# DLRM tower: an eighth table read by one-hot matmul, offsets computed on ScalarE, and a new interleaving of transposes, products and layer-1 slices

A Trainium2 kernel in raw Bass, reviewed for correctness before it was run.

## The reference

~~~python
import numpy as np
import jax
import jax.numpy as jnp
def _softmax(x, axis=-1):
    return jax.nn.softmax(x, axis=axis)
def _gelu(x):
    return jax.nn.gelu(x, approximate=True)
def _silu(x):
    return jax.nn.silu(x)
def _sigmoid(x):
    return jax.nn.sigmoid(x)
def _layernorm(x, axis=-1, eps=1e-05):
    m = jnp.mean(x, axis=axis, keepdims=True)
    v = jnp.var(x, axis=axis, keepdims=True)
    return (x - m) / jnp.sqrt(v + eps)
def _scatter_add(tgt, idx, src, axis=0):
    return tgt.at[idx].add(src)
def _segment_sum(src, seg, n):
    return jax.ops.segment_sum(src, seg, n)
kernel_name = 'mk_dlrm_tower_d1_rec_r8_c52220'
def setup_inputs(seed: int=0):
    np.random.seed(seed)
    _w = jnp.asarray
    def _rec_inputs():
        import jax
        import jax.numpy as jnp
        _tk = jax.random.key(seed)
        ids = jnp.stack([jax.random.randint(jax.random.fold_in(_tk, 200 + f), (512,), 0, v, jnp.int32) for f, v in enumerate([1000, 1000, 1250, 125000, 12500, 12500, 1000, 1000, 12500, 12500, 12500, 12500, 12500, 1250, 12500, 1250, 12500, 1250, 1000, 1000, 1000, 1000, 1000, 1000, 1000, 1000])], axis=1)
        tbl_0 = 0.05 * jax.random.normal(jax.random.fold_in(_tk, 500 + 0), (1000, 128), jnp.float32)
        tbl_1 = 0.05 * jax.random.normal(jax.random.fold_in(_tk, 500 + 1), (1000, 128), jnp.float32)
        tbl_2 = 0.05 * jax.random.normal(jax.random.fold_in(_tk, 500 + 2), (1250, 128), jnp.float32)
        tbl_3 = 0.05 * jax.random.normal(jax.random.fold_in(_tk, 500 + 3), (125000, 128), jnp.float32)
        tbl_4 = 0.05 * jax.random.normal(jax.random.fold_in(_tk, 500 + 4), (12500, 128), jnp.float32)
        tbl_5 = 0.05 * jax.random.normal(jax.random.fold_in(_tk, 500 + 5), (12500, 128), jnp.float32)
        tbl_6 = 0.05 * jax.random.normal(jax.random.fold_in(_tk, 500 + 6), (1000, 128), jnp.float32)
        tbl_7 = 0.05 * jax.random.normal(jax.random.fold_in(_tk, 500 + 7), (1000, 128), jnp.float32)
        tbl_8 = 0.05 * jax.random.normal(jax.random.fold_in(_tk, 500 + 8), (12500, 128), jnp.float32)
        tbl_9 = 0.05 * jax.random.normal(jax.random.fold_in(_tk, 500 + 9), (12500, 128), jnp.float32)
        tbl_10 = 0.05 * jax.random.normal(jax.random.fold_in(_tk, 500 + 10), (12500, 128), jnp.float32)
        tbl_11 = 0.05 * jax.random.normal(jax.random.fold_in(_tk, 500 + 11), (12500, 128), jnp.float32)
        tbl_12 = 0.05 * jax.random.normal(jax.random.fold_in(_tk, 500 + 12), (12500, 128), jnp.float32)
        tbl_13 = 0.05 * jax.random.normal(jax.random.fold_in(_tk, 500 + 13), (1250, 128), jnp.float32)
        tbl_14 = 0.05 * jax.random.normal(jax.random.fold_in(_tk, 500 + 14), (12500, 128), jnp.float32)
        tbl_15 = 0.05 * jax.random.normal(jax.random.fold_in(_tk, 500 + 15), (1250, 128), jnp.float32)
        tbl_16 = 0.05 * jax.random.normal(jax.random.fold_in(_tk, 500 + 16), (12500, 128), jnp.float32)
        tbl_17 = 0.05 * jax.random.normal(jax.random.fold_in(_tk, 500 + 17), (1250, 128), jnp.float32)
        tbl_18 = 0.05 * jax.random.normal(jax.random.fold_in(_tk, 500 + 18), (1000, 128), jnp.float32)
        tbl_19 = 0.05 * jax.random.normal(jax.random.fold_in(_tk, 500 + 19), (1000, 128), jnp.float32)
        tbl_20 = 0.05 * jax.random.normal(jax.random.fold_in(_tk, 500 + 20), (1000, 128), jnp.float32)
        tbl_21 = 0.05 * jax.random.normal(jax.random.fold_in(_tk, 500 + 21), (1000, 128), jnp.float32)
        tbl_22 = 0.05 * jax.random.normal(jax.random.fold_in(_tk, 500 + 22), (1000, 128), jnp.float32)
        tbl_23 = 0.05 * jax.random.normal(jax.random.fold_in(_tk, 500 + 23), (1000, 128), jnp.float32)
        tbl_24 = 0.05 * jax.random.normal(jax.random.fold_in(_tk, 500 + 24), (1000, 128), jnp.float32)
        tbl_25 = 0.05 * jax.random.normal(jax.random.fold_in(_tk, 500 + 25), (1000, 128), jnp.float32)
        _rk = jax.random.fold_in(_tk, 7)
        r_dense_proj = -0.000520686 + 1.00062 * jax.random.normal(jax.random.fold_in(_rk, 101), (512, 128), jnp.float32)
        W_top1 = 0.0405887 * jax.random.normal(jax.random.fold_in(_tk, 801), (607, 512), jnp.float32)
        W_top2 = 0.0441942 * jax.random.normal(jax.random.fold_in(_tk, 802), (512, 256), jnp.float32)
        W_top3 = 0.0625 * jax.random.normal(jax.random.fold_in(_tk, 803), (256, 1), jnp.float32)
        b_top1 = jnp.zeros((512,), jnp.float32)
        b_top2 = jnp.zeros((256,), jnp.float32)
        return (r_dense_proj, ids, tbl_0, tbl_1, tbl_2, tbl_3, tbl_4, tbl_5, tbl_6, tbl_7, tbl_8, tbl_9, tbl_10, tbl_11, tbl_12, tbl_13, tbl_14, tbl_15, tbl_16, tbl_17, tbl_18, tbl_19, tbl_20, tbl_21, tbl_22, tbl_23, tbl_24, tbl_25, W_top1, b_top1, W_top2, b_top2, W_top3)
    r_dense_proj, ids, tbl_0, tbl_1, tbl_2, tbl_3, tbl_4, tbl_5, tbl_6, tbl_7, tbl_8, tbl_9, tbl_10, tbl_11, tbl_12, tbl_13, tbl_14, tbl_15, tbl_16, tbl_17, tbl_18, tbl_19, tbl_20, tbl_21, tbl_22, tbl_23, tbl_24, tbl_25, W_top1, b_top1, W_top2, b_top2, W_top3 = _rec_inputs()
    def _L0_rec_setup():
        import jax, jax.numpy as jnp
        import numpy as np
        key = jax.random.key(seed)
        k1, k2 = jax.random.split(key)
        B, N_SPARSE, D = (2048, 26, 128)
        dense_proj = jax.random.normal(k1, (B, D), dtype=jnp.float32)
        sparse_embs = jax.random.normal(k2, (B, N_SPARSE, D), dtype=jnp.float32)
        return {'dense_proj': dense_proj, 'sparse_embs': sparse_embs}
    _L0_rec_all = _L0_rec_setup()
    _L0_rec_in = {k: v for k, v in _L0_rec_all.items() if k in ()}
    del _L0_rec_all
    return {'r_dense_proj': r_dense_proj, 'ids': ids, 'tbl_0': tbl_0, 'tbl_1': tbl_1, 'tbl_2': tbl_2, 'tbl_3': tbl_3, 'tbl_4': tbl_4, 'tbl_5': tbl_5, 'tbl_6': tbl_6, 'tbl_7': tbl_7, 'tbl_8': tbl_8, 'tbl_9': tbl_9, 'tbl_10': tbl_10, 'tbl_11': tbl_11, 'tbl_12': tbl_12, 'tbl_13': tbl_13, 'tbl_14': tbl_14, 'tbl_15': tbl_15, 'tbl_16': tbl_16, 'tbl_17': tbl_17, 'tbl_18': tbl_18, 'tbl_19': tbl_19, 'tbl_20': tbl_20, 'tbl_21': tbl_21, 'tbl_22': tbl_22, 'tbl_23': tbl_23, 'tbl_24': tbl_24, 'tbl_25': tbl_25, 'W_top1': W_top1, 'b_top1': b_top1, 'W_top2': W_top2, 'b_top2': b_top2, 'W_top3': W_top3}
def reference(r_dense_proj, ids, tbl_0, tbl_1, tbl_2, tbl_3, tbl_4, tbl_5, tbl_6, tbl_7, tbl_8, tbl_9, tbl_10, tbl_11, tbl_12, tbl_13, tbl_14, tbl_15, tbl_16, tbl_17, tbl_18, tbl_19, tbl_20, tbl_21, tbl_22, tbl_23, tbl_24, tbl_25, W_top1, b_top1, W_top2, b_top2, W_top3):
    import jax
    import jax.numpy as jnp
    def _L0_rec_ref(dense_proj, sparse_embs):
        import jax, jax.numpy as jnp
        import numpy as np
        all_vecs = jnp.concatenate([dense_proj[:, None, :], sparse_embs], axis=1)
        n = all_vecs.shape[1]
        interactions = jnp.einsum('bnd,bmd->bnm', all_vecs, all_vecs)
        rows, cols = np.triu_indices(n, k=1)
        interact_flat = interactions[:, rows, cols]
        return jnp.concatenate([dense_proj, interact_flat], axis=1)
    e = jnp.stack([tbl_0[ids[:, 0]], tbl_1[ids[:, 1]], tbl_2[ids[:, 2]], tbl_3[ids[:, 3]], tbl_4[ids[:, 4]], tbl_5[ids[:, 5]], tbl_6[ids[:, 6]], tbl_7[ids[:, 7]], tbl_8[ids[:, 8]], tbl_9[ids[:, 9]], tbl_10[ids[:, 10]], tbl_11[ids[:, 11]], tbl_12[ids[:, 12]], tbl_13[ids[:, 13]], tbl_14[ids[:, 14]], tbl_15[ids[:, 15]], tbl_16[ids[:, 16]], tbl_17[ids[:, 17]], tbl_18[ids[:, 18]], tbl_19[ids[:, 19]], tbl_20[ids[:, 20]], tbl_21[ids[:, 21]], tbl_22[ids[:, 22]], tbl_23[ids[:, 23]], tbl_24[ids[:, 24]], tbl_25[ids[:, 25]]], axis=1)
    z = _L0_rec_ref(r_dense_proj, e)
    z = z.reshape(z.shape[0], -1)
    h = jnp.concatenate([z, r_dense_proj], axis=1)
    h = jnp.maximum(h @ W_top1 + b_top1, 0.0)
    h = jnp.maximum(h @ W_top2 + b_top2, 0.0)
    y = h @ W_top3
    return y
_drawn_inputs = setup_inputs
def setup_inputs(seed=0):
    import zlib
    import numpy as np
    out = dict(_drawn_inputs(seed))
    spreads = {'b_top1': (0.0, 0.1), 'b_top2': (0.0, 0.1)}
    factors = {}
    for name, (base, spread) in spreads.items():
        noise = np.random.default_rng([zlib.crc32(name.encode()), seed]).standard_normal(out[name].shape)
        drawn = base * np.exp(spread * noise) if base else spread * noise
        out[name] = jnp.asarray(drawn.astype(out[name].dtype))
    for name, factor in factors.items():
        out[name] = (out[name] * factor).astype(out[name].dtype)
    return out
~~~

## The kernel before

This version passed the check below.

~~~python
import concourse.bass as bass
from concourse import mybir
from contextlib import ExitStack
BATCH = 512
DIM = 128
TABLES = 26
VECS = TABLES + 1
TILE = 128
TILES = BATCH // TILE
HALF = TILE // 2
HID1 = 512
HID2 = 256
S1 = HID1 // 128
S2 = HID2 // 128
QUADS = 4
PER_QUAD = HALF // QUADS
CHUNKS = 5
PREFIX = [1, 6, 11, 16]
CUT = [5, 10, 15, 20]
SUFFIX = [22, 17, 0, 5]
PICKED = 7
PICK_ROWS = 1000
PER_PART = 8
PICK_PARTS = PICK_ROWS // PER_PART
PIECE = PER_PART // 2
GATHERED = TABLES - PICKED
GROUPS = [(f, min(4, GATHERED - f)) for f in range(0, GATHERED, 4)]
NG = len(GROUPS)
BATCHES = [(0, 256), (256, 128), (384, 128)]
def build_dlrm(nc, a, y_out):
    fp32 = mybir.dt.float32
    fp32r = mybir.dt.float32r
    fp16 = mybir.dt.float16
    i32 = mybir.dt.int32
    ALU = mybir.AluOpType
    ACT = mybir.ActivationFunctionType
    ctx = ExitStack()
    with ctx:
        def sb(name, shape, dt=fp32):
            return ctx.enter_context(nc.sbuf_tensor(name, shape, dt))
        def bank(name):
            return ctx.enter_context(nc.psum_tensor(name, [128, 512], fp32))
        def sem(name):
            return ctx.enter_context(nc.semaphore(name))
        ids = sb("ids", [128, TILES, GATHERED], i32)
        rows = [sb(f"rows{i}", [128, GATHERED, DIM]) for i in range(2)]
        vecs = sb("vecs", [128, BATCH, VECS])
        dense = sb("dense", [128, BATCH])
        pairs = sb("pairs", [128, CHUNKS, BATCH])
        w1 = sb("w1", [128, CHUNKS, HID1])
        w1_dense = sb("w1_dense", [128, HID1])
        w1_dense2 = sb("w1_dense2", [128, 2, HID1])
        w2 = sb("w2", [128, S1, HID2])
        w3 = sb("w3", [128, S2])
        b1 = sb("b1", [128, S1])
        b2 = sb("b2", [128, S2])
        identity = sb("identity", [128, 128])
        h1 = sb("h1", [128, S1, 256])
        h2 = sb("h2", [128, S2, 256])
        y = sb("y", [1, BATCH])
        first_row = sb("first_row", [PICK_PARTS, 1])
        pick_ids = [sb(f"pick_ids{i}", [PICK_PARTS, BATCH], i32) for i in range(2)]
        offset = [sb(f"offset{i}", [PICK_PARTS, BATCH], fp16) for i in range(2)]
        table = [sb(f"table{i}", [PICK_PARTS, PER_PART, DIM]) for i in range(2)]
        table_hi = [sb(f"table_hi{i}", [PICK_PARTS, PER_PART, DIM], fp32r) for i in range(2)]
        table_lo = [sb(f"table_lo{i}", [PICK_PARTS, PER_PART, DIM], fp32r) for i in range(2)]
        onehot = [sb(f"onehot{i}", [PICK_PARTS, PIECE, BATCH], fp32r) for i in range(2)]
        turned = [bank(f"turned{i}") for i in range(2)]
        gram = [bank(f"gram{i}") for i in range(2)]
        shared = [bank(f"shared{i}") for i in range(2)]
        h2_sum = bank("h2_sum")
        y_sum = bank("y_sum")
        ids_in = sem("ids_in")
        first_in = sem("first_in")
        dense_in = sem("dense_in")
        w1_in = sem("w1_in")
        w1d_in = sem("w1d_in")
        w2_in = sem("w2_in")
        small_in = sem("small_in")
        pick_ids_in = [sem(f"pick_ids_in{i}") for i in range(2)]
        table_in = [sem(f"table_in{i}") for i in range(2)]
        rows_in = [[sem(f"rows_in{i}_{g}") for g in range(NG)] for i in range(2)]
        ident_zero = sem("ident_zero")
        ident_ready = sem("ident_ready")
        pairs_zero = sem("pairs_zero")
        w1_dense_ready = sem("w1_dense_ready")
        dense_placed = sem("dense_placed")
        table_hi_ready = sem("table_hi_ready")
        table_lo_ready = sem("table_lo_ready")
        offset_ready = sem("offset_ready")
        onehot_ready = sem("onehot_ready")
        piece_used = sem("piece_used")
        picked_placed = sem("picked_placed")
        turned_ready = sem("turned_ready")
        turned_placed = sem("turned_placed")
        gram_ready = sem("gram_ready")
        suffix_act = sem("suffix_act")
        suffix_dve = sem("suffix_dve")
        pairs_act = sem("pairs_act")
        pairs_dve = sem("pairs_dve")
        h1_sum_ready = sem("h1_sum_ready")
        h1_ready = sem("h1_ready")
        h2_sum_ready = sem("h2_sum_ready")
        h2_ready = sem("h2_ready")
        y_sum_ready = sem("y_sum_ready")
        y_ready = sem("y_ready")
        y_stored = sem("y_stored")
        block = ctx.enter_context(nc.Block())
        def load_pick_ids(eng, u):
            if u >= 2:
                eng.wait_ge(offset_ready, u - 1)
            eng.dma_start(pick_ids[u % 2][:, :], a["pick_ids"][u:u + 1, :].to_broadcast([PICK_PARTS, BATCH])
                          ).then_inc(pick_ids_in[u % 2], 16)
        def load_table(eng, u):
            if u >= 2:
                eng.wait_ge(table_hi_ready, u - 1)
                eng.wait_ge(table_lo_ready, u - 1)
            eng.dma_start(table[u % 2][:, :, :],
                          a[f"tbl_{GATHERED + u}"].rearrange("(p r) d -> p r d", r=PER_PART)
                          ).then_inc(table_in[u % 2], 16)
        @block.sync
        def _(sp):
            sp.dma_start(ids[:, :, :], a["ids"]).then_inc(ids_in, 16)
            load_table(sp, 0)
            load_pick_ids(sp, 1)
            load_table(sp, 1)
            sp.dma_start(dense[:, :], a["dense_t"]).then_inc(dense_in, 16)
            sp.dma_start(w1_dense2[:, :, :], a["w1_dense"]).then_inc(w1d_in, 16)
            sp.dma_start(b1[:, :], a["b1"]).then_inc(small_in, 16)
            sp.dma_start(b2[:, :], a["b2"]).then_inc(small_in, 16)
            sp.dma_start(w3[:, :], a["w3"]).then_inc(small_in, 16)
            sp.dma_start(w1[:, :, :], a["w1_pairs"]).then_inc(w1_in, 16)
            for u in range(2, PICKED):
                load_pick_ids(sp, u)
                load_table(sp, u)
            sp.dma_start(w2[:, :, :], a["w2"]).then_inc(w2_in, 16)
            sp.wait_ge(y_ready, len(BATCHES))
            sp.dma_start(y_out, y[:, :]).then_inc(y_stored, 16)
            sp.wait_ge(y_stored, 16)
        @block.gpsimd
        def _(pool):
            nc.gpsimd.memset(identity[:, :], 0.0).then_inc(ident_zero, 1)
            pool.wait_ge(ident_zero, 1)
            nc.gpsimd.affine_select(out=identity[:, :], in_=identity[:, :], compare_op=ALU.not_equal,
                                    fill=1.0, base=0, pattern=[[-1, 128]],
                                    channel_multiplier=1).then_inc(ident_ready, 1)
            pool.wait_ge(ids_in, 16)
            for t in range(TILES):
                for g, (f0, n) in enumerate(GROUPS):
                    if t >= 2:
                        pool.wait_ge(turned_ready, NG * (t - 2) + g + 1)
                    for f in range(f0, f0 + n):
                        pool.indirect_dma_start(
                            rows[t % 2][:, f, :], None, a[f"tbl_{f}"],
                            bass.IndirectOffsetOnAxis(ids[:, t, f:f + 1], 0)).then_inc(rows_in[t % 2][g], 16)
        @block.tensor
        def _(pe):
            def pick(u):
                if u >= 2:
                    pe.wait_ge(picked_placed, u - 1)
                for half in range(2):
                    for part in range(2):
                        if half == 0 and part == 0:
                            pe.wait_ge(table_hi_ready, u + 1)
                        if half == 0 and part == 1:
                            pe.wait_ge(table_lo_ready, u + 1)
                        side = (table_hi, table_lo)[part][u % 2]
                        for k in range(PIECE):
                            c = half * PIECE + k
                            if part == 0:
                                pe.wait_ge(onehot_ready, PER_PART * u + c + 1)
                            last = nc.tensor.matmul(shared[u % 2][:, :], side[:, c, :], onehot[half][:, k, :],
                                                    start=c == 0 and part == 0,
                                                    stop=c == PER_PART - 1 and part == 1)
                    last.then_inc(piece_used, 1)
            def turn(t, g):
                k = t * NG + g
                f0, n = GROUPS[g]
                pe.wait_ge(rows_in[t % 2][g], 16 * n * (t // 2 + 1))
                if k >= 2:
                    pe.wait_ge(turned_placed, k - 1)
                for u in range(n):
                    last = nc.tensor.transpose(turned[k % 2][:, u * 128:(u + 1) * 128],
                                               rows[t % 2][:, f0 + u, :], identity[:, :])
                last.then_inc(turned_ready, 1)
            def products(t, half):
                if half == 0:
                    pe.wait_ge(turned_placed, NG * (t + 1))
                if t == 0 and half == 0:
                    pe.wait_ge(dense_placed, 1)
                    pe.wait_ge(picked_placed, PICKED)
                if t >= 1:
                    pe.wait_ge(pairs_act, 2 * t + half - 1)
                    pe.wait_ge(pairs_dve, 2 * t + half - 1)
                for i in range(PER_QUAD):
                    for j in range(QUADS):
                        x = vecs[:, t * TILE + half * HALF + PER_QUAD * j + i, :]
                        last = nc.tensor.matmul(gram[half][32 * j:32 * j + VECS, i * VECS:(i + 1) * VECS],
                                                x, x, start=True, stop=True)
                last.then_inc(gram_ready, 1)
            def layer1(b):
                b0, n = BATCHES[b]
                cols = slice(b0, b0 + n)
                if b == 0:
                    pe.wait_ge(dense_in, 16)
                    pe.wait_ge(w1_in, 16)
                    pe.wait_ge(w1_dense_ready, 1)
                for s in range(S1):
                    if s >= 2:
                        pe.wait_ge(h1_ready, S1 * b + s - 1)
                    o = slice(s * 128, (s + 1) * 128)
                    out = shared[s % 2][:, (s // 2) * n:(s // 2) * n + n]
                    nc.tensor.matmul(out, w1_dense[:, o], dense[:, cols], start=True, stop=False)
                    if s == 0:
                        pe.wait_ge(pairs_act, (b0 + n) // HALF)
                        pe.wait_ge(pairs_dve, (b0 + n) // HALF)
                    for c in range(CHUNKS):
                        last = nc.tensor.matmul(out, w1[:, c, o], pairs[:, c, cols],
                                                start=False, stop=c == CHUNKS - 1)
                    last.then_inc(h1_sum_ready, 1)
            def layer2(b):
                n = BATCHES[b][1]
                if b == 0:
                    pe.wait_ge(w2_in, 16)
                else:
                    pe.wait_ge(h2_ready, b)
                for o in range(S2):
                    for s in range(S1):
                        if o == 0:
                            pe.wait_ge(h1_ready, S1 * b + s + 1)
                        last = nc.tensor.matmul(h2_sum[:, o * n:(o + 1) * n],
                                                w2[:, s, o * 128:(o + 1) * 128], h1[:, s, 0:n],
                                                start=s == 0, stop=s == S1 - 1)
                last.then_inc(h2_sum_ready, 1)
            def layer3(b):
                n = BATCHES[b][1]
                if b == 0:
                    pe.wait_ge(small_in, 48)
                else:
                    pe.wait_ge(y_ready, b)
                pe.wait_ge(h2_ready, b + 1)
                for o in range(S2):
                    last = nc.tensor.matmul(y_sum[0:1, 0:n], w3[:, o:o + 1], h2[:, o, 0:n],
                                            start=o == 0, stop=o == S2 - 1)
                last.then_inc(y_sum_ready, 1)
            pick(0)
            pe.wait_ge(ident_ready, 1)
            pick(1)
            for g in range(NG):
                turn(0, g)
                pick(g + 2)
            for g in range(3):
                turn(1, g)
            products(0, 0)
            turn(1, 3)
            products(0, 1)
            turn(1, 4)
            products(1, 0)
            products(1, 1)
            turn(2, 0)
            turn(2, 1)
            layer1(0)
            turn(2, 2)
            layer2(0)
            turn(2, 3)
            layer3(0)
            turn(2, 4)
            products(2, 0)
            products(2, 1)
            turn(3, 0)
            turn(3, 1)
            layer1(1)
            turn(3, 2)
            turn(3, 3)
            turn(3, 4)
            products(3, 0)
            products(3, 1)
            layer2(1)
            layer3(1)
            layer1(2)
            layer2(2)
            layer3(2)
        def place_pairs(eng, copy, h, js, suffix_sem):
            def put(j, q, first, rows_n, cols_n):
                src = gram[h % 2][32 * j:32 * j + rows_n, 0:PER_QUAD * VECS].rearrange("n (i m) -> n m i", m=VECS)
                b0 = h * HALF + PER_QUAD * j
                dst = pairs[32 * q:32 * q + rows_n, CHUNKS - cols_n:CHUNKS, b0:b0 + PER_QUAD]
                return copy(dst, src[:, first + CHUNKS - cols_n:first + CHUNKS, :])
            for j in js:
                for q in range(QUADS):
                    last = put(j, q, SUFFIX[q], VECS, CHUNKS)
            last.then_inc(suffix_sem, 1)
            eng.wait_ge(suffix_sem, h + 1)
            for j in js:
                for q in range(QUADS):
                    last = put(j, q, PREFIX[q], CUT[q], CHUNKS)
            return last
        @block.scalar
        def _(act):
            def place_turned(t, g):
                k = t * NG + g
                f0, n = GROUPS[g]
                act.wait_ge(turned_ready, k + 1)
                nc.scalar.copy(vecs[:, t * TILE:(t + 1) * TILE, 1 + f0:1 + f0 + n].rearrange("d b n -> d n b"),
                               turned[k % 2][:, 0:n * 128].rearrange("d (n b) -> d n b", n=n)
                               ).then_inc(turned_placed, 1)
            def split_table(u):
                act.wait_ge(table_in[u % 2], 16 * (u // 2 + 1))
                if u >= 2:
                    act.wait_ge(piece_used, 2 * (u - 1))
                nc.scalar.copy(table_hi[u % 2][:, :, :], table[u % 2][:, :, :]).then_inc(table_hi_ready, 1)
            def place_picked(u):
                act.wait_ge(piece_used, 2 * (u + 1))
                nc.scalar.copy(vecs[:, :, 1 + GATHERED + u], shared[u % 2][:, :]).then_inc(picked_placed, 1)
            def act_pairs(h):
                act.wait_ge(gram_ready, h + 1)
                place_pairs(act, nc.scalar.copy, h, (0, 2), suffix_act).then_inc(pairs_act, 1)
            def relu1(b):
                n = BATCHES[b][1]
                for s in range(S1):
                    act.wait_ge(h1_sum_ready, S1 * b + s + 1)
                    nc.scalar.activation(h1[:, s, 0:n], shared[s % 2][:, (s // 2) * n:(s // 2) * n + n],
                                         ACT.Relu, bias=b1[:, s:s + 1]).then_inc(h1_ready, 1)
            load_pick_ids(act, 0)
            act.dma_start(first_row[:, :], a["first_row"]).then_inc(first_in, 16)
            split_table(0)
            split_table(1)
            act.wait_ge(dense_in, 16)
            nc.scalar.copy(vecs[:, :, 0], dense[:, :]).then_inc(dense_placed, 1)
            place_picked(0)
            split_table(2)
            for u in range(1, PICKED):
                place_picked(u)
                if u + 2 < PICKED:
                    split_table(u + 2)
                if u - 1 < NG:
                    place_turned(0, u - 1)
            for g in range(3):
                place_turned(1, g)
            act.wait_ge(pairs_zero, 1)
            act_pairs(0)
            place_turned(1, 3)
            place_turned(1, 4)
            act_pairs(1)
            act_pairs(2)
            act_pairs(3)
            place_turned(2, 0)
            place_turned(2, 1)
            act.wait_ge(small_in, 48)
            relu1(0)
            place_turned(2, 2)
            place_turned(2, 3)
            place_turned(2, 4)
            act_pairs(4)
            act_pairs(5)
            place_turned(3, 0)
            place_turned(3, 1)
            relu1(1)
            place_turned(3, 2)
            place_turned(3, 3)
            place_turned(3, 4)
            act_pairs(6)
            act_pairs(7)
            relu1(2)
        @block.vector
        def _(dve):
            def relu2(b):
                b0, n = BATCHES[b]
                dve.wait_ge(h2_sum_ready, b + 1)
                for o in range(S2):
                    last = nc.vector.tensor_scalar(h2[:, o, 0:n], h2_sum[:, o * n:(o + 1) * n],
                                                   b2[:, o:o + 1], 0.0, ALU.add, ALU.max)
                last.then_inc(h2_ready, 1)
                dve.wait_ge(y_sum_ready, b + 1)
                nc.vector.tensor_copy(y[:, b0:b0 + n], y_sum[0:1, 0:n]).then_inc(y_ready, 1)
            def dve_pairs(h):
                dve.wait_ge(gram_ready, h + 1)
                place_pairs(dve, nc.vector.tensor_copy, h, (1, 3), suffix_dve).then_inc(pairs_dve, 1)
            def compare(u, half):
                if u >= 1:
                    dve.wait_ge(piece_used, 2 * (u - 1) + half + 1)
                for k in range(PIECE):
                    nc.vector.tensor_scalar(onehot[half][:, k, :], offset[u % 2][:, :], float(half * PIECE + k),
                                            None, ALU.is_equal).then_inc(onehot_ready, 1)
            dve.wait_ge(first_in, 16)
            for u in range(PICKED):
                dve.wait_ge(pick_ids_in[u % 2], 16 * (u // 2 + 1))
                nc.vector.tensor_scalar(offset[u % 2][:, :], pick_ids[u % 2][:, :], first_row[:, 0:1], None,
                                        ALU.subtract).then_inc(offset_ready, 1)
                dve.wait_ge(offset_ready, u + 1)
                compare(u, 0)
                dve.wait_ge(table_hi_ready, u + 1)
                if u >= 2:
                    dve.wait_ge(piece_used, 2 * (u - 1))
                nc.vector.tensor_tensor(table_lo[u % 2][:, :, :], table[u % 2][:, :, :],
                                        table_hi[u % 2][:, :, :].bitcast(fp32), ALU.subtract).then_inc(table_lo_ready, 1)
                compare(u, 1)
                if u == 2:
                    nc.vector.memset(pairs[:, :, :], 0.0).then_inc(pairs_zero, 1)
            dve.wait_ge(w1d_in, 16)
            nc.vector.tensor_tensor(w1_dense[:, :], w1_dense2[:, 0, :], w1_dense2[:, 1, :],
                                    ALU.add).then_inc(w1_dense_ready, 1)
            dve.wait_ge(pairs_zero, 1)
            for h in range(4):
                dve_pairs(h)
            dve.wait_ge(small_in, 48)
            relu2(0)
            dve_pairs(4)
            dve_pairs(5)
            dve_pairs(6)
            dve_pairs(7)
            relu2(1)
            relu2(2)
def kernel(**inputs):
    import numpy as _np
    import concourse.bacc as _bacc
    from concourse import mybir as _mybir
    from concourse.bass_utils import run_bass_kernel_spmd as _run
    x = {k: _np.asarray(v) for k, v in inputs.items()}
    W1 = x["W_top1"]
    row_of = {}
    for n in range(VECS):
        for m in range(n + 1, VECS):
            row_of[n, m] = DIM + len(row_of)
    n_pairs = len(row_of)
    w1_pairs = _np.zeros((128, CHUNKS, HID1), W1.dtype)
    for q in range(QUADS):
        for c in range(CHUNKS):
            for n in range(VECS):
                m = (PREFIX if n < CUT[q] else SUFFIX)[q] + c
                k = row_of.pop((min(n, m), max(n, m)), None)
                if k is not None:
                    w1_pairs[32 * q + n, c] = W1[k]
    assert not row_of
    ids = x["ids"]
    arrays = {
        "ids": ids[:, :GATHERED].reshape(TILES, 128, GATHERED).transpose(1, 0, 2),
        "pick_ids": ids[:, GATHERED:].T,
        "first_row": PER_PART * _np.arange(PICK_PARTS, dtype=_np.float32)[:, None],
        "dense_t": x["r_dense_proj"].T,
        "w1_dense": _np.stack([W1[:DIM], W1[DIM + n_pairs:]], axis=1),
        "w1_pairs": w1_pairs,
        "w2": x["W_top2"].reshape(S1, 128, HID2).transpose(1, 0, 2),
        "w3": x["W_top3"].reshape(S2, 128).T,
        "b1": x["b_top1"].reshape(S1, 128).T,
        "b2": x["b_top2"].reshape(S2, 128).T,
    }
    for f in range(TABLES):
        arrays[f"tbl_{f}"] = x[f"tbl_{f}"]
    nc = _bacc.Bacc("TRN2", target_bir_lowering=False, num_devices=1)
    arrays = {k: _np.ascontiguousarray(v) for k, v in arrays.items()}
    aps = {k: nc.dram_tensor(f"in_{k}", v.shape, _mybir.dt.from_np(v.dtype), kind="ExternalInput").ap()
           for k, v in arrays.items()}
    y_out = nc.dram_tensor("out_y", (BATCH, 1), _mybir.dt.float32, kind="ExternalOutput").ap()
    build_dlrm(nc, aps, y_out.rearrange("b o -> o b"))
    r = _run(nc, [{f"in_{k}": v for k, v in arrays.items()}], core_ids=[0])
    return r.results[0]["out_y"]
~~~

## The change

One more 1000-row table moves from indirect gathers to the one-hot matmul path, so GpSimd issues 18 gathers per tile instead of 19. The subtraction that turns ids into per-partition offsets moves from VectorE to a ScalarE activation with a negated bias, which frees VectorE for the comparisons. The schedule is also tightened: tile 1's first transposes slip between the last picks. Layer 1 is issued in pairs of slices, so TensorE has work while ScalarE applies the ReLUs.

~~~diff
--- before.py
+++ after.py
@@ -17,9 +17,9 @@
 CHUNKS = 5
 PREFIX = [1, 6, 11, 16]
 CUT = [5, 10, 15, 20]
 SUFFIX = [22, 17, 0, 5]
-PICKED = 7
+PICKED = 8
 PICK_ROWS = 1000
 PER_PART = 8
 PICK_PARTS = PICK_ROWS // PER_PART
 PIECE = PER_PART // 2
@@ -57,9 +57,9 @@
         identity = sb("identity", [128, 128])
         h1 = sb("h1", [128, S1, 256])
         h2 = sb("h2", [128, S2, 256])
         y = sb("y", [1, BATCH])
-        first_row = sb("first_row", [PICK_PARTS, 1])
+        minus_first = sb("minus_first", [PICK_PARTS, 1])
         pick_ids = [sb(f"pick_ids{i}", [PICK_PARTS, BATCH], i32) for i in range(2)]
         offset = [sb(f"offset{i}", [PICK_PARTS, BATCH], fp16) for i in range(2)]
         table = [sb(f"table{i}", [PICK_PARTS, PER_PART, DIM]) for i in range(2)]
         table_hi = [sb(f"table_hi{i}", [PICK_PARTS, PER_PART, DIM], fp32r) for i in range(2)]
@@ -197,16 +197,16 @@
                         x = vecs[:, t * TILE + half * HALF + PER_QUAD * j + i, :]
                         last = nc.tensor.matmul(gram[half][32 * j:32 * j + VECS, i * VECS:(i + 1) * VECS],
                                                 x, x, start=True, stop=True)
                 last.then_inc(gram_ready, 1)
-            def layer1(b):
+            def layer1(b, slices=range(S1)):
                 b0, n = BATCHES[b]
                 cols = slice(b0, b0 + n)
                 if b == 0:
                     pe.wait_ge(dense_in, 16)
                     pe.wait_ge(w1_in, 16)
                     pe.wait_ge(w1_dense_ready, 1)
-                for s in range(S1):
+                for s in slices:
                     if s >= 2:
                         pe.wait_ge(h1_ready, S1 * b + s - 1)
                     o = slice(s * 128, (s + 1) * 128)
                     out = shared[s % 2][:, (s // 2) * n:(s // 2) * n + n]
@@ -248,10 +248,12 @@
             pick(1)
             for g in range(NG):
                 turn(0, g)
                 pick(g + 2)
-            for g in range(3):
-                turn(1, g)
+            turn(1, 0)
+            pick(7)
+            turn(1, 1)
+            turn(1, 2)
             products(0, 0)
             turn(1, 3)
             products(0, 1)
             turn(1, 4)
@@ -265,20 +267,22 @@
             turn(2, 3)
             layer3(0)
             turn(2, 4)
             products(2, 0)
-            products(2, 1)
             turn(3, 0)
             turn(3, 1)
-            layer1(1)
+            products(2, 1)
             turn(3, 2)
             turn(3, 3)
+            layer1(1, [0, 1])
             turn(3, 4)
             products(3, 0)
             products(3, 1)
+            layer1(1, [2, 3])
+            layer1(2, [0, 1])
             layer2(1)
+            layer1(2, [2, 3])
             layer3(1)
-            layer1(2)
             layer2(2)
             layer3(2)
         def place_pairs(eng, copy, h, js, suffix_sem):
             def put(j, q, first, rows_n, cols_n):
@@ -303,8 +307,14 @@
                 act.wait_ge(turned_ready, k + 1)
                 nc.scalar.copy(vecs[:, t * TILE:(t + 1) * TILE, 1 + f0:1 + f0 + n].rearrange("d b n -> d n b"),
                                turned[k % 2][:, 0:n * 128].rearrange("d (n b) -> d n b", n=n)
                                ).then_inc(turned_placed, 1)
+            def find_offset(u):
+                act.wait_ge(pick_ids_in[u % 2], 16 * (u // 2 + 1))
+                if u >= 2:
+                    act.wait_ge(onehot_ready, PER_PART * (u - 1))
+                nc.scalar.activation(offset[u % 2][:, :], pick_ids[u % 2][:, :], ACT.Identity,
+                                     bias=minus_first[:, 0:1]).then_inc(offset_ready, 1)
             def split_table(u):
                 act.wait_ge(table_in[u % 2], 16 * (u // 2 + 1))
                 if u >= 2:
                     act.wait_ge(piece_used, 2 * (u - 1))
@@ -314,29 +324,34 @@
                 nc.scalar.copy(vecs[:, :, 1 + GATHERED + u], shared[u % 2][:, :]).then_inc(picked_placed, 1)
             def act_pairs(h):
                 act.wait_ge(gram_ready, h + 1)
                 place_pairs(act, nc.scalar.copy, h, (0, 2), suffix_act).then_inc(pairs_act, 1)
-            def relu1(b):
+            def relu1(b, slices=range(S1)):
                 n = BATCHES[b][1]
-                for s in range(S1):
+                for s in slices:
                     act.wait_ge(h1_sum_ready, S1 * b + s + 1)
                     nc.scalar.activation(h1[:, s, 0:n], shared[s % 2][:, (s // 2) * n:(s // 2) * n + n],
                                          ACT.Relu, bias=b1[:, s:s + 1]).then_inc(h1_ready, 1)
             load_pick_ids(act, 0)
-            act.dma_start(first_row[:, :], a["first_row"]).then_inc(first_in, 16)
+            act.dma_start(minus_first[:, :], a["minus_first"]).then_inc(first_in, 16)
+            act.wait_ge(first_in, 16)
+            find_offset(0)
             split_table(0)
+            find_offset(1)
             split_table(1)
             act.wait_ge(dense_in, 16)
             nc.scalar.copy(vecs[:, :, 0], dense[:, :]).then_inc(dense_placed, 1)
+            find_offset(2)
             place_picked(0)
             split_table(2)
             for u in range(1, PICKED):
+                if u + 2 < PICKED:
+                    find_offset(u + 2)
                 place_picked(u)
                 if u + 2 < PICKED:
                     split_table(u + 2)
-                if u - 1 < NG:
-                    place_turned(0, u - 1)
-            for g in range(3):
+                place_turned(*((0, u - 1) if u - 1 < NG else (1, u - 1 - NG)))
+            for g in range(1, 3):
                 place_turned(1, g)
             act.wait_ge(pairs_zero, 1)
             act_pairs(0)
             place_turned(1, 3)
@@ -351,17 +366,18 @@
             place_turned(2, 2)
             place_turned(2, 3)
             place_turned(2, 4)
             act_pairs(4)
-            act_pairs(5)
             place_turned(3, 0)
             place_turned(3, 1)
-            relu1(1)
+            act_pairs(5)
             place_turned(3, 2)
             place_turned(3, 3)
+            relu1(1, [0, 1])
             place_turned(3, 4)
             act_pairs(6)
             act_pairs(7)
+            relu1(1, [2, 3])
             relu1(2)
         @block.vector
         def _(dve):
             def relu2(b):
@@ -381,13 +397,9 @@
                     dve.wait_ge(piece_used, 2 * (u - 1) + half + 1)
                 for k in range(PIECE):
                     nc.vector.tensor_scalar(onehot[half][:, k, :], offset[u % 2][:, :], float(half * PIECE + k),
                                             None, ALU.is_equal).then_inc(onehot_ready, 1)
-            dve.wait_ge(first_in, 16)
             for u in range(PICKED):
-                dve.wait_ge(pick_ids_in[u % 2], 16 * (u // 2 + 1))
-                nc.vector.tensor_scalar(offset[u % 2][:, :], pick_ids[u % 2][:, :], first_row[:, 0:1], None,
-                                        ALU.subtract).then_inc(offset_ready, 1)
                 dve.wait_ge(offset_ready, u + 1)
                 compare(u, 0)
                 dve.wait_ge(table_hi_ready, u + 1)
                 if u >= 2:
@@ -435,9 +447,9 @@
     ids = x["ids"]
     arrays = {
         "ids": ids[:, :GATHERED].reshape(TILES, 128, GATHERED).transpose(1, 0, 2),
         "pick_ids": ids[:, GATHERED:].T,
-        "first_row": PER_PART * _np.arange(PICK_PARTS, dtype=_np.float32)[:, None],
+        "minus_first": -PER_PART * _np.arange(PICK_PARTS, dtype=_np.float32)[:, None],
         "dense_t": x["r_dense_proj"].T,
         "w1_dense": _np.stack([W1[:DIM], W1[DIM + n_pairs:]], axis=1),
         "w1_pairs": w1_pairs,
         "w2": x["W_top2"].reshape(S1, 128, HID2).transpose(1, 0, 2),
~~~

## The check

The check is the build for the chip, then a run in the instruction-level simulator with its race detector on. The run must end, and the outputs must be finite and agree with the reference within bounds. The ways it can end:

A. it passes
B. a data race: two accesses to the same memory (SBUF, PSUM or DRAM) that nothing orders, a PSUM bank conflict among them
C. a semaphore race: a wait that different increments can meet, or an increment or clear that is not ordered with a wait and can change what the wait sees
D. deadlock or hang: instructions wait on each other for ever, whether the build finds the cycle, the simulator stops, or the run times out
E. NaN or inf turns up in an output or on the way
F. wrong values: finite, but they differ from the reference by more than the check allows
G. a read of memory that was never written or still holds another tile's data, or an access out of bounds
H. the build refuses the kernel: no space, an operand or instruction that the hardware rules do not allow, or a check of the builder such as low-precision accumulation
I. the chip stops the program with an error

## The review, before the run

**Constants.** `PICKED = 8` gives `GATHERED = 18`. Tables 18 to 25 all have 1000 rows, so the pick path fits. `GROUPS` has sizes 4, 4, 4, 4, 2 and `NG` stays 5.

**Checked and safe**
- `pick_ids`: `load_pick_ids` waits `offset_ready >= u - 1`, now raised by ScalarE after it has read the buffer. The `pick_ids_in` totals 16, 32, 48, 64 are each consumed before the next load.
- `offset`: `find_offset(u)` waits `onehot_ready >= 8(u-1)`, exactly the end of `compare(u-2)`.
- Pick deadlock: `find_offset(u+2)` needs `compare(u)`, which needs `table_hi_ready >= u + 1` and `pick(u-1)`. Both precede it. No cycle found for u = 0..7.
- `table`, `table_hi`, `table_lo` and `shared` during the picks keep their old waits. `products(0, 0)` waits for all 8 `picked_placed`.
- Numerics: ids minus 8p are integers below 1000 in magnitude, exact in fp16.
- SBUF use falls slightly, since `rows` and `ids` shrink.

**Least trusted: the `place_turned` sequence on ScalarE.** The loop runs u = 1..7 and calls `place_turned(*((0, u - 1) if u - 1 < NG else (1, u - 1 - NG)))`. That gives (0,0) to (0,4), then (1,0) at u = 6 and (1,1) at u = 7. Next comes `for g in range(1, 3)`, which calls (1,1) again and then (1,2).

The repeated (1,1) passes its wait at once (`turned_ready >= 7`). It reads `turned[0]` again, rewrites the same columns of `vecs`, and adds an extra `turned_placed`. The counts become (1,1)=7, repeat=8, (1,2)=9, (1,3)=10, (1,4)=11. From there every TensorE wait on this semaphore is one placement too weak:
- `turn(1, 3)` has k = 8 and waits for 7, which the first (1,1) meets. It writes `turned[0]` with nothing ordering it after the repeated read. `products(0, 0)` in between delays TensorE but adds no ordering.
- `turn(1, 4)` has k = 9 and waits for 8, which the repeat meets. It may overwrite `turned[1]` while (1,2) reads it.
- `products(1, 0)` waits for 10, reached after (1,3). It reads all 27 vectors of tile 1, including features 16 and 17 that (1,4) writes. Its other waits, `pairs_act >= 1` and `pairs_dve >= 1`, come from half 0, and ScalarE runs `act_pairs(0)` before (1,3) and (1,4). Those columns can still be unwritten, so a NaN is possible here too.

**Second place: the layer-1 tail.** TensorE now runs `layer1(1, [2, 3])`, `layer1(2, [0, 1])`, `layer2(1)`.
- For b = 2, s = 0 there is no `h1_ready` wait, because that wait is under `if s >= 2`. The first matmul writes `shared[0]` columns 0:128 while `relu1(1)` for s = 2 may read columns 128:256 of that bank. The Trainium skill's page "PSUM — Partial Sum Buffer" says a TensorE write and a ScalarE read in one bank and quadrant collide even on disjoint columns. The old order had `layer2(1)`, waiting `h1_ready >= 8`, in between.
- `h1` has one buffer. `h1_sum_ready` reaches 9 before `layer2(1)`, so `relu1(2)` may overwrite `h1[:, 0, 0:128]` while `layer2(1)` still needs batch 1's values.

The later `products` and `turn` reorderings show no cycle, and the extra increment only loosens waits, so a hang is unlikely. All `turned_placed` increments come from ScalarE in program order, so this is not a semaphore race.

An earlier unordered pair is the repeated read of `turned[0]` against the write in `turn(1, 3)`. An ordering-based detector reports it before the tile-1 products can read unwritten `vecs`.

Chances: A 2%, B 83%, C 2%, D 2%, E 3%, F 2%, G 5%, H 1%, I 0%.

Forecast: B

## The result

The version read memory that it had not written, or went out of bounds.

~~~text
RuntimeError: Attempt to read data for sbuf tensor vecs (id: 9) accessed memory that's partially uninitialized
~~~

## The repair

A later version passed the same check. Against the failing version:

~~~diff
--- before.py
+++ after.py
@@ -206,7 +206,7 @@
                     pe.wait_ge(w1_in, 16)
                     pe.wait_ge(w1_dense_ready, 1)
                 for s in slices:
-                    if s >= 2:
+                    if S1 * b + s >= 2:
                         pe.wait_ge(h1_ready, S1 * b + s - 1)
                     o = slice(s * 128, (s + 1) * 128)
                     out = shared[s % 2][:, (s // 2) * n:(s // 2) * n + n]
@@ -219,7 +219,7 @@
                                                 start=False, stop=c == CHUNKS - 1)
                     last.then_inc(h1_sum_ready, 1)
             def layer2(b):
-                n = BATCHES[b][1]
+                b0, n = BATCHES[b]
                 if b == 0:
                     pe.wait_ge(w2_in, 16)
                 else:
@@ -229,18 +229,18 @@
                         if o == 0:
                             pe.wait_ge(h1_ready, S1 * b + s + 1)
                         last = nc.tensor.matmul(h2_sum[:, o * n:(o + 1) * n],
-                                                w2[:, s, o * 128:(o + 1) * 128], h1[:, s, 0:n],
+                                                w2[:, s, o * 128:(o + 1) * 128], h1[:, s, b0 % 256:b0 % 256 + n],
                                                 start=s == 0, stop=s == S1 - 1)
                 last.then_inc(h2_sum_ready, 1)
             def layer3(b):
-                n = BATCHES[b][1]
+                b0, n = BATCHES[b]
                 if b == 0:
                     pe.wait_ge(small_in, 48)
                 else:
                     pe.wait_ge(y_ready, b)
                 pe.wait_ge(h2_ready, b + 1)
                 for o in range(S2):
-                    last = nc.tensor.matmul(y_sum[0:1, 0:n], w3[:, o:o + 1], h2[:, o, 0:n],
+                    last = nc.tensor.matmul(y_sum[0:1, 0:n], w3[:, o:o + 1], h2[:, o, b0 % 256:b0 % 256 + n],
                                             start=o == 0, stop=o == S2 - 1)
                 last.then_inc(y_sum_ready, 1)
             pick(0)
@@ -326,10 +326,10 @@
                 act.wait_ge(gram_ready, h + 1)
                 place_pairs(act, nc.scalar.copy, h, (0, 2), suffix_act).then_inc(pairs_act, 1)
             def relu1(b, slices=range(S1)):
-                n = BATCHES[b][1]
+                b0, n = BATCHES[b]
                 for s in slices:
                     act.wait_ge(h1_sum_ready, S1 * b + s + 1)
-                    nc.scalar.activation(h1[:, s, 0:n], shared[s % 2][:, (s // 2) * n:(s // 2) * n + n],
+                    nc.scalar.activation(h1[:, s, b0 % 256:b0 % 256 + n], shared[s % 2][:, (s // 2) * n:(s // 2) * n + n],
                                          ACT.Relu, bias=b1[:, s:s + 1]).then_inc(h1_ready, 1)
             load_pick_ids(act, 0)
             act.dma_start(minus_first[:, :], a["minus_first"]).then_inc(first_in, 16)
@@ -350,7 +350,7 @@
                 if u + 2 < PICKED:
                     split_table(u + 2)
                 place_turned(*((0, u - 1) if u - 1 < NG else (1, u - 1 - NG)))
-            for g in range(1, 3):
+            for g in range(2, 3):
                 place_turned(1, g)
             act.wait_ge(pairs_zero, 1)
             act_pairs(0)
@@ -384,7 +384,7 @@
                 b0, n = BATCHES[b]
                 dve.wait_ge(h2_sum_ready, b + 1)
                 for o in range(S2):
-                    last = nc.vector.tensor_scalar(h2[:, o, 0:n], h2_sum[:, o * n:(o + 1) * n],
+                    last = nc.vector.tensor_scalar(h2[:, o, b0 % 256:b0 % 256 + n], h2_sum[:, o * n:(o + 1) * n],
                                                    b2[:, o:o + 1], 0.0, ALU.add, ALU.max)
                 last.then_inc(h2_ready, 1)
                 dve.wait_ge(y_sum_ready, b + 1)
~~~

## Which parts matter

Each of these was run through the same check:

- only the part of the repair at lines 353 to 387 (from `for g in range(1, 3):`) of the failing version: failed with a data race ("PsumBankConflict: PSUM bank conflict (core 0): Activation READ(shared0) and the earlier PE WRITE(shared0) both use PSUM bank 4, partitions 0-31, and nothing orders them: the earlier instruction is PE instruction #771 and engine Activation is only synchronized with PE instructions through #764. Two engines may not access one 2048-byte PSUM bank within the same 32-partition quadrant at the same time, reads included and whether or not their bytes overlap (here partitions 0-127 on PE and 0-127 on Activation): the bank is one single-ported RAM per partition a")
- the repair without its part at lines 209 to 209 (from `if s >= 2:`) of the failing version: failed with a data race ("PsumBankConflict: PSUM bank conflict (core 0): Activation READ(shared0) and the earlier PE WRITE(shared0) both use PSUM bank 4, partitions 0-31, and nothing orders them: the earlier instruction is PE instruction #771 and engine Activation is only synchronized with PE instructions through #764. Two engines may not access one 2048-byte PSUM bank within the same 32-partition quadrant at the same time, reads included and whether or not their bytes overlap (here partitions 0-127 on PE and 0-127 on Activation): the bank is one single-ported RAM per partition a")
- the repair without its part at lines 243 to 243 (from `last = nc.tensor.matmul(y_sum[0:1, 0:n], w3[:, o:o + 1], h2[:, o, 0:n]`) of the failing version: gave wrong values ("output 0 (512, 1): relative error 6.811e-01 (under 2e-2 is asked for); farthest at (448, 0): 0.36210301518440247 for -0.6939388513565063")
- the repair without its part at lines 329 to 332 (from `n = BATCHES[b][1]`) of the failing version: failed with a data race ("RaceCondition: Single-core race (core 0) / WRITE(h1) without proper synchronization with prior op READ(h1) which is PE instruction #783, but this WRITE is only synchronized with PE instructions through #776. / Prior Instruction I-1283 :  PE Matmult wait:S[h1_ready]>=5 out=[dt.float32@h2_sum_set:[[512, 128], [1, 128]]] in=[dt.float32@h1_set:[[1024, 128], [1, 128]], dt.float32@w2_set:[[1024, 128], [1, 128]]] start_tensor_calc=True stop_tensor_calc=False tile_size=(128, 128) tile_position=(0, 0) ")
- only the part of the repair at lines 209 to 209 (from `if s >= 2:`) of the failing version: read memory that it had not written, or went out of bounds, as before
- only the part of the repair at lines 222 to 222 (from `n = BATCHES[b][1]`) of the failing version: read memory that it had not written, or went out of bounds, as before

## Why

The fault is a group placed twice on ScalarE. In the loop over `u` = 1..7, `place_turned(*((0, u - 1) if u - 1 < NG else (1, u - 1 - NG)))` places (0,0) to (0,4), then (1,0) at u = 6 and (1,1) at u = 7. The next loop, `for g in range(1, 3):`, starts at (1,1) again.

Each call increments `turned_placed`. The counts are (0,4) = 5, (1,0) = 6, (1,1) = 7, the repeat = 8, (1,2) = 9, (1,3) = 10, (1,4) = 11.

TensorE runs `turn(1, 4)` and then `products(1, 0)`, which waits `turned_placed >= NG * 2` = 10. That value was meant to say that (1,4) is placed, but (1,3) now reaches it. ScalarE can start copying (1,4) only at `turned_ready >= 10`, which `turn(1, 4)` itself raises just before `products(1, 0)`. The other waits ask for `pairs_act` and `pairs_dve` of 1, which come from half 0.

The products then read all 27 columns of `vecs` for a batch row of tile 1. Group (1,4) has f0 = 16 and n = 2, so columns 17 and 18 have no earlier writer there. The other columns are written, hence "partially uninitialized". The extra increment weakens the waits of tiles 2 and 3 in the same way.

In the repair, `for g in range(2, 3):` removes the fault. (1,4) becomes placement 10 again, and the wait means what it says. This is a cure, not a silencing. The run with only lines 353 to 387 no longer gives the uninitialized read; it stops at a PSUM bank conflict instead. Line 387 also changes in that part, but it moves only columns of `h2`, so it cannot affect `vecs`. The range edit on its own was not run.

Two further faults lay behind the first.

- **Bank `shared0`.** Under `if s >= 2:`, batch 2's s = 0 has no wait. `layer1(2, [0, 1])` now directly follows `layer1(1, [2, 3])`, so it can write the bank while ScalarE reads batch 1's s = 2. `S1 * b + s >= 2` gives `h1_ready >= 7`, which is that read. The repair without this line fails with the conflict.
- **Buffer `h1`.** `layer2(1)` now follows `layer1(2, [0, 1])`, so `relu1(2)` can overwrite columns that `layer2(1)` still reads. The repair without lines 329 to 332 reports WRITE(h1) against a matmul with `wait:S[h1_ready]>=5`. That wait value is `layer2(1)` with o = 0, s = 0. Moving batch 2 to columns 128:256 through `b0 % 256` separates the two, and `layer2` has to read from the same place.

The `h2` edits look unnecessary. `relu2(b)` waits `y_sum_ready >= b + 1` before the next `relu2` writes `h2`, so reuse was already ordered. The wrong values without line 243 show only that reader and writer must name the same columns. Dropping both edits together was not run. Lines 209 and 222, each run alone, leave the first failure unchanged.

Not settled: the message does not name the reading instruction, so `products(1, 0)` follows from the count alone. Nor does any run show whether the detector would report the repeated read of `turned[0]` against `turn(1, 3)`, a pair that the code also leaves unordered.

## On a chip

By the code, it could do harm: nothing makes `products(1, 0)` wait for the last group of tile 1, so it could use whatever bytes SBUF holds in those columns and spoil outputs. The overview page of the Trainium skill says that engines run in parallel and that unsynchronised access to the same memory is a real hazard. No run on a chip is shown.

## The review in hindsight

The review found the line, the shifted counts and the read by `products(1, 0)` of features 16 and 17, but chose B and gave G 5%. The step that went wrong is "An ordering-based detector reports it before the tile-1 products can read unwritten `vecs`." It assumed which report comes first.

It also wrote "Those columns can still be unwritten, so a NaN is possible here too", although the failure class for a read of unwritten memory was there to choose.

The code made G much likelier than 5%. (1,4) cannot be copied before `turn(1, 4)` ends, and `products(1, 0)` is the next thing on TensorE, so the premature read is very likely in actual time. The `turned[0]` pair has all of `products(0, 0)` between the transposes and the overwrite, so in a run the repeated read would probably be over by then. The race messages printed above speak of order, not of time, so this does not settle why no race was reported first.

Its second place was right on both counts: the runs of parts show the `shared0` conflict and the `h1` race as separate faults.

## What to carry to other kernels

When a loop absorbs the first items of a later loop, list every call of both in order and write the semaphore count beside each; one repeat makes every later threshold one event too weak. Then ask what data the first premature wait exposes, and whether that data has ever been written. When stages are interleaved anew, look for waits or program order that a neighbouring stage used to supply: here a bank and a buffer both lost theirs, and both faults stayed hidden behind the first one.
